# A change to a kernel

A Trainium2 kernel in raw Bass for eight cores. Each change is traced through the code before it is run; then its result is given, and at the end why.

## The inputs

From the reference program:

~~~python
kernel_name = 'mk_seq_postln_d2_jaxref_1024_30f440'
~~~

The reference program's inputs, by name, type and shape, before any split over the cores:

~~~text
L0_attn_x: float32 [8, 2048, 1024]
L0_attn_Wi: float32 [128, 1024]
L0_attn_bi: float32 [128]
L0_attn_Ws: float32 [128, 1024]
L0_attn_bs: float32 [128]
L0_attn_Wo: float32 [1024, 128]
L0_attn_bo: float32 [1024]
L0_attn_A: float32 [128, 128]
L0_attn_B: float32 [128, 128]
L0_attn_C: float32 [128, 128]
L0_ffn_gate_w: float32 [8, 1024]
L0_ffn_gate_b: float32 [8]
L0_ffn_w1: float32 [8, 1024, 4096]
L0_ffn_b1: float32 [8, 4096]
L0_ffn_w2: float32 [8, 4096, 1024]
L0_ffn_b2: float32 [8, 1024]
L1_attn_Wk: float32 [1024, 1024]
L1_attn_Wq: float32 [1024, 1024]
L1_attn_Wv: float32 [1024, 1024]
L1_attn_Wu: float32 [1024, 1024]
L1_attn_kln_w: float32 [64]
L1_attn_kln_b: float32 [64]
L1_attn_qln_w: float32 [64]
L1_attn_qln_b: float32 [64]
L1_ffn_W_r: float32 [1024, 1024]
L1_ffn_W_k: float32 [1024, 1024]
L1_ffn_W_v: float32 [1024, 1024]
L1_ffn_mu_r: float32 [1024]
L1_ffn_mu_k: float32 [1024]
~~~

## The kernel

This version passes the check below. Parts that the changes do not touch are left out, as marked.

~~~python
import numpy as np
import concourse.bass as bass
import concourse.mybir as mybir
from concourse.bass_utils import run_bass_kernel_spmd
F32 = mybir.dt.float32
BF16 = mybir.dt.bfloat16
I32 = mybir.dt.int32
U32 = mybir.dt.uint32
AF = mybir.ActivationFunctionType
ALU = mybir.AluOpType
AX = mybir.AxisListType
T = 2048
D = 1024
NE = 8
HEADS = 16
TS = 512
EPS = 1e-5
HALF = 1024
NHALF = 256
COPIED = [k % 2 == 0 and (k // 2) % 8 != 7 for k in range(NHALF)]
NCOPY = sum(COPIED)
KIND = [[K for K in range(2 * NHALF) if COPIED[K % NHALF] == c] for c in (False, True)]
TURN = {K: i for kind in KIND for i, K in enumerate(kind)}
YW = 2560
BLOB = {}
# ... lines 26 to 31 left out
NBLOB = _o
BBLOB = {"ident": 0, "tri": 128, "ones": 256, "maskA": 384, "maskB": 512, "blk": 640}
def build():
    nc = bass.Bass("TRN2", target_bir_lowering=False)
    def din(name, shape, dtype=F32):
        return nc.dram_tensor(name, list(shape), dtype, kind="ExternalInput").ap()
    def scratch(name, shape, dtype):
        return nc.dram_tensor(name, list(shape), dtype).ap()
# ... lines 40 to 51 left out
    out_d = nc.dram_tensor("out", [T, D], F32, kind="ExternalOutput").ap()
# ... lines 53 to 60 left out
    def place(name, shape, dtype, off):
        per = int(np.prod(shape[1:])) * mybir.dt.size(dtype)
        assert off % 32 == 0 and off + per <= 212832, (name, off, per)
        return nc.alloc_sbuf_tensor_at(name, list(shape), dtype, offset=base + off)[:]
    HT, YT, XE, RG, SM = 0, 65536, 147456, 163840, 188416
    blob = place("blob_s", [128, NBLOB], F32, SM + 16384)
    bblob = place("bblob_s", [128, 768], BF16, SM + 18816)
    def cst(name):
        a, b = BLOB[name]
        return blob[:, a:b]
    def bcst(name):
        return bblob[:, BBLOB[name]:BBLOB[name] + 128]
    identF, identB = cst("ident"), bcst("ident")
    tanh_bf = place("tanh_bf", [128, T], BF16, SM)
    u_bf = place("u_bf", [128, T], BF16, SM + 4096)
    sp_bf = place("sp_bf", [128, T], BF16, SM + 8192)
    spf = [place("spf0", [128, HALF], F32, YT + 32768), place("spf1", [128, HALF], F32, SM + 12288)]
    state = [place("state0", [128, HALF], BF16, YT + 36864),
             place("state1", [128, HALF], BF16, SM + 4096)]
    Mw = place("Mw", [128, D], BF16, SM + 20352)
    AT = place("AT_s", [128, 128], BF16, SM + 22400)
    BT = place("BT_s", [128, 128], BF16, SM + 22656)
    g12 = place("g12", [128, 2, 8, 2], F32, SM + 22912)
    gidx = place("gidx", [128, 8, 8], I32, SM + 24128)
    rpos = place("rpos", [128, 2, 16], I32, SM + 23168)
    ntab = place("ntab", [128, 2, 4, 8], I32, SM + 23296)
    bnst = place("bnst", [128, 8, 2, 6], F32, SM + 23552)
    mv = place("mv", [128, 8, 2], F32, SM + 23936)
    rstd = place("rstd", [128, 8], F32, SM + 24000)
    nmr = place("nmr", [128, 8], F32, SM + 24032)
    lnv = place("lnv", [128, 8], F32, SM + 24064)
    xTb = place("xTb", [128, 8, T], BF16, HT)
    WiB = place("WiB", [128, 8, 128], BF16, YT)
    WsB = place("WsB", [128, 8, 128], BF16, YT + 2048)
    Cb = place("Cb", [128, 128], BF16, YT + 4096)
    WoB = place("WoB", [128, D], BF16, YT + 4608)
    z8 = place("z8", [128, 8, D], F32, HT)
    x1b = place("x1b", [128, 8, D], BF16, HT + 32768)
    x1T = [place("x1T%d" % i, [128, 8, 128], F32, HT + 49152 + 4096 * i) for i in range(2)]
    xt = [place("xt%d" % i, [128, D], F32, HT + 57344 + 4096 * i) for i in range(2)]
    bo_bc = place("bo_bc", [128, D], F32, XE + 12288)
    GT = HT + 49152
    def gtile(name, i, shape):
        return place(name, [128] + shape, F32, GT + 256 * i)
    lg = gtile("lg", 0, [8, 8]); pp = gtile("pp", 1, [8, 8]); gsum = gtile("gsum", 2, [8, 1])
    grec = gtile("grec", 3, [8, 1]); top8 = gtile("top8", 4, [8, 8])
    idx8 = place("idx8", [128, 8, 8], U32, GT + 256 * 5)
    idf = gtile("idf", 6, [8, 2])
    oh = [gtile("oh0", 7, [8, 8]), gtile("oh1", 8, [8, 8])]
    msk = gtile("msk", 9, [8, 8])
    cum = gtile("cum", 10, [9, 8])
    mskb = place("mskb", [128, 64], BF16, GT + 256 * 12)
    cumb = place("cumb", [128, 72], BF16, GT + 256 * 12 + 128)
    rk = gtile("rk", 14, [8, 8])
    ncnt = place("ncnt", [128, 8], F32, GT + 256 * 15 - 0)
    scum = place("scum", [128, 8], F32, GT + 256 * 15 + 32)
    sexc = place("sexc", [128, 8], F32, GT + 256 * 15 + 64)
    tabf = place("tabf", [128, 4, 8], F32, GT + 256 * 15 + 96)
    rkt = gtile("rkt", 16, [8, 8]); prod = gtile("prod", 17, [8, 8])
    posf = gtile("posf", 18, [2, 8])
    grmx = gtile("grmx", 19, [8, 1])
    tab2 = place("tab2", [128, 2, 8], F32, GT + 256 * 20)
    half = place("half", [128, 8], I32, GT + 256 * 20 + 64)
    gixf = gtile("gixf", 21, [8, 8])
    hT = place("hT", [128, 32, 1024], BF16, HT)
    yT = place("yT", [128, 8, YW], F32, YT)
    xeT = place("xeT", [128, 8, 1024], BF16, XE)
    ring = [[place("ringf%d" % i, [128, 2048], BF16, RG + 4096 * i) for i in range(2)],
            [place("ringb%d" % i, [128, 2048], BF16, RG + 8192 + 4096 * i) for i in range(2)]]
    xst = place("xst", [128, 4, D], BF16, RG + 16384)
    ysb = [place("ysb%d" % i, [128, D], F32, XE + 4096 * i) for i in range(3)]
    cY1 = [place("cy1_0", [128, D], F32, SM), place("cy1_1", [128, D], F32, HT)]
    cY2 = [place("cy2_0", [128, D], F32, SM + 4096), place("cy2_1", [128, D], F32, HT + 4096)]
    cX1 = [place("cx1_0", [128, D], F32, SM + 8192), place("cx1_1", [128, D], F32, HT + 8192)]
    cXb = [place("cxb_0", [128, D], BF16, SM + 12288), place("cxb_1", [128, D], BF16, HT + 12288)]
    xT2 = place("xT2", [128, 8, T], BF16, 0)
    Vg = place("Vg", [128, 16, HEADS, 128], BF16, 32768)
    Qh = [[place("Qh%d_%d" % (i, h), [66, T], BF16, 98304 + (i * 4 + h) * 4096)
           for h in range(2)] for i in range(4)]
    Kh = [[place("Kh%d_%d" % (i, h), [66, T], BF16, 98304 + (i * 4 + 2 + h) * 4096)
           for h in range(2)] for i in range(4)]
    AO = 163904
    aoT = place("aoT", [128, 8, T], BF16, AO)
    WvB = place("WvB", [128, 8, D], BF16, AO)
    wst = [place("wst%d" % i, [128, 8, 128], F32, AO + 16384 + 4096 * i) for i in range(2)]
    wqkb = [place("wqkb%d" % i, [128, 8, 128], BF16, AO + 24576 + 2048 * i) for i in range(2)]
    wsum = place("wsum", [128, 16], F32, AO + 28672)
    wmean = [place("wmean%d" % i, [128, 16], F32, AO + 32832 + 64 * i) for i in range(2)]
    sqb = [place("sqb%d" % i, [128, TS], BF16, AO + 28736 + 1024 * i) for i in range(2)]
    rsb = [place("rsb%d" % i, [128, TS], BF16, AO + 30784 + 1024 * i) for i in range(2)]
    PT = [place("PT%d" % i, [128, 1024], BF16, 196672 + 2048 * i) for i in range(3)]
    mch = place("mch", [128, 16, 4], F32, 202816)
    mcol = place("mcol", [128, 16], F32, 203072)
    mhi = place("mhi", [16, 128], BF16, 203136)
    mlo = place("mlo", [16, 128], BF16, 203392)
    qtmp = [place("qtmp%d" % i, [128, TS], BF16, 198720 + 2048 * i) for i in range(2)]
    rl = place("rl", [128, TS], F32, SM + 22400 - 2048)
    WuB = place("WuB", [128, 8, D], BF16, 0)
    WrB = place("WrB", [128, 8, D], BF16, 16384)
    x3 = place("x3", [128, 16, D], F32, 32768)
    x3T = place("x3T", [128, 8, 2050], BF16, 98304)
    WkB = place("WkB", [128, 8, D], BF16, 131104)
    WvfB = place("WvfB", [128, 8, D], BF16, 147488)
    x3b = place("x3b", [128, D], BF16, 196672)
    dmx = place("dmx", [128, 8, TS], BF16, AO)
    xr = place("xr", [128, 8, TS], BF16, AO + 8192)
    xk = place("xk", [128, 8, TS], BF16, AO + 16384)
    ka = place("ka", [128, 8, TS], BF16, AO + 24576)
    rg = place("rg", [128, 4, D], BF16, 0)
    zo = [place("zo%d" % i, [128, D], F32, 8192 + 4096 * i) for i in range(2)]
    krl = [place("krl%d" % i, [128, TS], BF16, 196672 + 2048 + 1024 * i) for i in range(2)]
    ps_all = nc.psum_tensor("ps_all", [128, 4096], F32).__enter__()[:]
    ps_bf = ps_all.bitcast(BF16)
    def bank(i, n=1):
        return ps_all[:, i * TS:(i + n) * TS]
    def sem(name):
        return nc.alloc_semaphore(name=name)
    def ge(eng, s, n):
        if n > 0:
            eng.wait_ge(s, n)
    bar = sem("bar")
    def barrier(eng, n):
        eng.drain().then_inc(bar, 1)
        eng.wait_ge(bar, 5 * n)
    def regs_ap(t, ap, reg):
        x = t.lower_ap(ap)
        return mybir.PhysicalAccessPattern(ap=x.ap, offset=x.offset, dtype=x.dtype,
                                           memref=x.memref, memsetref=x.memsetref,
                                           shape_register=reg, bass_ap=x.bass_ap)
    def held(t, out, lhsT, rhs, start, stop, reg=None, shared=False):
        mov = t.lower_ap(rhs) if reg is None else regs_ap(t, rhs, reg)
        dst = t.lower_ap(out) if reg is None else regs_ap(t, out, reg)
        inst = mybir.InstMatmult(
            start_tensor_calc=start, stop_tensor_calc=stop, is_transpose=False,
            is_fmap_onezero=False, is_weight_onezero=False, tile_size=(128, 128),
            tile_position=(0, 0), ldweights=False,
            bass_skip_group_check=shared, name=nc.get_next_instruction_name(),
            engine=mybir.EngineType.PE, ins=[mov, t.lower_ap(lhsT)], outs=[dst])
        return t.add_instruction(inst)
    def set_extents(t, move_cls, n0, n1, one_r):
        slots = [one_r] * 16
        slots[4], slots[12] = n0, n1
        ids = [nc.lookup_reg("%s" % r.name).reg_id for r in slots]
        word = [178, 16] + [0] * 10 + [1, 2, 0, 0, 0, 1] + [0] * 14 + ids + [0] * 16
        uses = [mybir.RegisterAccess(regref=r.name, dtype=mybir.dt.int32) for r in slots]
        t.add_instruction(move_cls(
            name=nc.get_next_instruction_name(), engine=mybir.EngineType.PE,
            ins=[uses[0], uses[4], uses[12]], outs=[], isa_opcode=178, instr=word, verify=True,
            op_name="MoveShape", ant_isa_is_sequencer_only=True, shape_registers=[0, 1],
            dge=False, registers=uses))
    def free_address(eng, ins, value):
        head, last = ins.ins.outs[0].reg_ap_offset.rsplit("_", 1)
        for q in range(int(last) - 6, int(last) + 1):
            try:
                reg = nc.lookup_reg("%s_%d" % (head, q))
            except Exception:
                continue
            if reg.allocated:
                eng.free_register(type(value.val)("%s_%d" % (head, q), eng.engine))
# ... lines 220 to 242 left out
    def slot(K):
        return ring[COPIED[K % NHALF]][TURN[K] % 2]
    def wait_weights(t, K):
        t.wait_ge(wl[COPIED[K % NHALF]][TURN[K] % 2], 16 * (TURN[K] // 2 + 1))
    def wait_slot(eng, K):
        if TURN[K] >= 2:
            E, c = divmod(KIND[COPIED[K % NHALF]][TURN[K] - 2], 32)
            if c < 16:
                eng.wait_ge(hmm, 32 * E + 2 * c + 2)
            else:
                eng.wait_ge(ymm, 16 * E + c - 16 + 1)
    def first_two(P, copied):
        return [K for K in KIND[copied] if K // NHALF == P][:2]
    def cnt3(s, n):
        return (n - s + 2) // 3
    def tensor_program(t):
        def c_chunk(n):
            lo = n * TS
            cb = bank(6 + n % 2)
            t.matmul(cb, BT, u_bf[:, lo:lo + TS], start=True, stop=True)
            if n == 0:
                t.matmul(cb[:, 1:TS], AT, sp_bf[:, 0:TS - 1], start=False,
                         stop=True, skip_group_check=True).then_inc(mmc, 1)
            else:
                t.matmul(cb, AT, sp_bf[:, lo - 1:lo + TS - 1], start=False,
                         stop=True, skip_group_check=True).then_inc(mmc, 1)
        t.wait_ge(wsm, 96)
        for nt in range(4):
# ... lines 271 to 284 left out
        for j in range(2):
            mm = t.matmul(bank(4 + j), Cb, WoB[:, j * TS:(j + 1) * TS], start=True, stop=True)
        mm.then_inc(mmM, 1)
        t.wait_ge(evu, 4)
# ... lines 289 to 292 left out
        for s in range(1, HALF):
            t.wait_ge(act, s)
            held(t, bank(6 + s // TS)[:, s % TS:s % TS + 1], AT, tanh_bf[:, s - 1:s],
                 False, True, shared=True).then_inc(spe, 1)
        def scan_step(s):
            n = s // TS
            t.wait_ge(act, s)
            t.matmul(bank(6 + n % 2)[:, s % TS:s % TS + 1], AT, tanh_bf[:, s - 1:s],
                     start=False, stop=True, skip_group_check=True).then_inc(spe, 1)
        def route(P):
            t.wait_ge(stt, P + 1)
            for tt in range(8):
# ... lines 305 to 307 left out
                for j in range(2):
                    mm = t.matmul(bank(2 * (tt % 2) + j), state[P][:, lo:lo + 128],
                                  Mw[:, j * TS:(j + 1) * TS], start=True, stop=True)
                mm.then_inc(atm, 1)
            t.wait_ge(zev, 8 * P + 8)
            def gate_mm(tt):
                t.wait_ge(tev, 8 * P + tt + 1)
                for dk in range(8):
                    mm = t.matmul(bank(4)[:, tt * 8:tt * 8 + 8], x1T[tt % 2][:, dk, :],
                                  cst("gw")[:, dk * 8:dk * 8 + 8],
                                  start=(dk == 0), stop=(dk == 7))
                mm.then_inc(gmm, 1)
            for tt in range(8):
                n = 8 * P + tt
                t.wait_ge(x1r, n + 1)
                ge(t, tev, n - 1)
                ps = bank(2 * (tt % 2), 2)
                for dk in range(8):
                    mm = t.transpose(ps[:, dk * 128:(dk + 1) * 128],
                                     z8[:, tt, dk * 128:(dk + 1) * 128], identF)
                mm.then_inc(ttx, 1)
# ... lines 329 to 331 left out
            t.wait_ge(gch, 28 * P + 13)
            t.matmul(bank(5)[:, 0:64], bcst("tri"), mskb, start=True, stop=False)
            t.matmul(bank(5)[:, 0:64], bcst("ones"), cumb[:, 0:64], start=False, stop=True)
            t.matmul(bank(5)[:, 64:72], bcst("ones"), cumb[:, 64:72], start=True,
                     stop=True).then_inc(rmm, 1)
        r0, r1 = t.shape_register(0), t.shape_register(1)
        n0, n1 = t.alloc_register("n0"), t.alloc_register("n1")
# ... lines 339 to 342 left out
        def experts(P):
            step = [HALF]
            def hook(w):
                if P == 0 and w % 4 == 3:
                    scan_step(step[0])
                    step[0] += 1
            def xe_tile(E, j):
                J = 8 * E + j
                t.wait_ge(xg[j % 4], 16 * (J // 4 + 1))
                ge(t, xel, J - 1)
                ps = ps_bf[:, (2 + j % 2) * D:(3 + j % 2) * D]
                for dk in range(8):
                    mm = t.transpose(ps[:, dk * 128:(dk + 1) * 128],
                                     xst[:, j % 4, dk * 128:(dk + 1) * 128], identB)
                mm.then_inc(xtp, 1)
            for j in range(8):
                xe_tile(8 * P, j)
            for e in range(8):
                E = 8 * P + e
# ... lines 362 to 406 left out
        def tail(P):
            for j in range(16):
                if j >= 2:
                    t.wait_ge(yca if j % 2 == 0 else ycv, 8 * P + j // 2)
                ps = bank(2 * (j % 2), 2)
                for ob in range(8):
                    mm = t.transpose(ps[:, ob * 128:(ob + 1) * 128],
                                     yT[:, ob, j * 128:(j + 1) * 128], identF)
                mm.then_inc(ttr, 1)
# ... lines 416 to 432 left out
    def scalar_program(a):
# ... lines 434 to 443 left out
        def scan_step(s):
            if s > 0:
                a.wait_ge(spe, s)
            a.activation(tanh_bf[:, s:s + 1], bank(6 + (s // TS) % 2)[:, s % TS:s % TS + 1],
                         AF.Tanh).then_inc(act, 1)
# ... lines 449 to 465 left out
        def evict(n, tt):
            a.wait_ge(ttx, n + 1)
            ge(a, gmm, n - 1)
            a.activation(x1T[tt % 2].rearrange("p a b -> p (a b)"), bank(2 * (tt % 2), 2),
                         AF.Copy).then_inc(tev, 1)
        def experts(P):
            step = [HALF]
            def steps(k):
                if P == 0:
                    for _ in range(k):
                        scan_step(step[0])
                        step[0] += 1
            for e in range(8):
                E = 8 * P + e
# ... lines 480 to 503 left out
        def tail(P):
            for j in range(0, 16, 2):
                J = 16 * P + j
                a.wait_ge(ttr, J + 1)
                ge(a, yst[J % 3], 16 * (J // 3))
                a.activation(ysb[J % 3], bank(0, 2), AF.Copy).then_inc(yca, 1)
        def comb(n):
            b = n % 2 if n >= 8 else 0
            a.wait_ge(cva, n + 1)
            a.activation(lnv[:, 0:1], mv[:, 0, 1:2], AF.Ln, bias=cst("eps")).then_inc(clg, 1)
            a.wait_ge(clg, n + 1)
            a.activation(rstd[:, 0:1], lnv[:, 0:1], AF.Exp, scale=-0.5).then_inc(crs, 1)
            a.wait_ge(cnm, n + 1)
            a.activation(cX1[b], cX1[b], AF.Identity, bias=nmr[:, 0:1],
                         scale=rstd[:, 0:1]).then_inc(cx2, 1)
# ... lines 519 to 535 left out
    def vector_program(v):
# ... lines 537 to 571 left out
            def nxt(ins):
                ins.then_inc(gch, 1)
                k[0] += 1
                v.wait_ge(gch, k[0])
# ... lines 576 to 646 left out
        def experts(P):
            def xe_tile(E, j):
                v.wait_ge(xtp, 8 * E + j + 1)
                v.tensor_copy(out=xeT[:, :, j * 128:(j + 1) * 128],
                              in_=ps_bf[:, (2 + j % 2) * D:(3 + j % 2) * D].rearrange(
                                  "p (c q) -> p c q", c=8)).then_inc(xel, 1)
            for j in range(8):
                xe_tile(8 * P, j)
            for e in range(8):
                E = 8 * P + e
# ... lines 657 to 666 left out
        def tail(P):
            for j in range(1, 16, 2):
                J = 16 * P + j
                v.wait_ge(ttr, J + 1)
                ge(v, yst[J % 3], 16 * (J // 3))
                v.tensor_copy(out=ysb[J % 3], in_=bank(2, 2)).then_inc(ycv, 1)
# ... lines 673 to 716 left out
    def sync_program(s):
# ... lines 718 to 720 left out
        def load_copy(K):
            wait_slot(s, K)
            i = TURN[K] % NCOPY
            if K < NHALF:
                s.wait_ge(cw[i % 4], 16 * (i // 4 + 1))
            s.dma_start(out=slot(K), in_=wb_d[i]).then_inc(wl[1][TURN[K] % 2], 16)
# ... lines 727 to 739 left out
        def experts(P):
            for e in range(8):
                E = 8 * P + e
                for c in range(32):
# ... lines 744 to 747 left out
                    K = 32 * E + c
                    if COPIED[K % NHALF] and K not in first_two(P, True):
                        load_copy(K)
            if P == 1:
                comb_store(7)
        def tail(P):
            for j in range(16):
                J = 16 * P + j
                s.wait_ge(yca if j % 2 == 0 else ycv, 8 * P + j // 2 + 1)
                s.dma_start(out=ys_d[P][j * 128:(j + 1) * 128, :],
                            in_=ysb[J % 3]).then_inc(yst[J % 3], 16)
            for i in range(3):
                s.wait_ge(yst[i], 16 * cnt3(i, 16 * (P + 1)))
        def comb_load(n):
            b = n % 2 if n >= 8 else 0
            k = n if n < 8 else (n - 8) // 2 + (8 if b == 0 else 0)
            ge(s, x2s[b], 16 * k)
            s.dma_start(out=cX1[b], in_=x1_d[n * 128:(n + 1) * 128, :]).then_inc(gxl[b], 16)
        def comb_store(n):
            b = n % 2 if n >= 8 else 0
            s.wait_ge(cx2, n + 1)
            s.wait_ge(cxb, n + 1)
            s.dma_start(out=x2_d[n * 128:(n + 1) * 128, :], in_=cX1[b]).then_inc(x2s[b], 16)
            s.dma_start(out=x2b_d[n * 128:(n + 1) * 128, :], in_=cXb[b]).then_inc(x2bs[b], 16)
        for K in first_two(0, True):
            load_copy(K)
        barrier(s, 1)
# ... lines 775 to 777 left out
        barrier(s, 3)
        for K in first_two(1, True):
            load_copy(K)
        tail(0)
# ... lines 782 to 800 left out
    def gpsimd_program(g):
# ... lines 802 to 810 left out
        def cast(i):
            if i >= 4:
                g.wait_ge(cw[i % 4], 16 * (i // 4))
            g.dma_start(out=wb_d[i], in_=w_d[KIND[True][i]]).then_inc(cw[i % 4], 16)
        def load_cast(K):
            wait_slot(g, K)
            g.dma_start(out=slot(K), in_=w_d[K % NHALF]).then_inc(wl[0][TURN[K] % 2], 16)
# ... lines 818 to 833 left out
        def gather(n):
            b = n % 2 if n >= 8 else 0
            ge(g, cz, 2 * n - (2 if n > 8 else 0))
            for q, dst in ((0, cY1[b]), (1, cY2[b])):
                g.indirect_dma_start(
                    out=dst, out_offset=None, in_=ys_d[n // 8][:, :],
                    in_offset=bass.IndirectOffsetOnAxis(
                        ap=rpos[:, n // 8, q * 8 + n % 8:q * 8 + n % 8 + 1],
                        axis=0)).then_inc(gyl[b], 16)
        def rows(E, j):
            P, e = E // 8, E % 8
            J = 8 * E + j
            ge(g, xtp, J - 3)
            g.indirect_dma_start(
                out=xst[:, j % 4, :], out_offset=None, in_=xs_d[P][:, :],
                in_offset=bass.IndirectOffsetOnAxis(ap=gidx[:, e, j:j + 1],
                                                    axis=0)).then_inc(xg[j % 4], 16)
        def experts(P):
            for j in range(8):
                rows(8 * P, j)
            for e in range(8):
                E = 8 * P + e
                for c in range(32):
                    K = 32 * E + c
                    if not COPIED[K % NHALF] and K not in first_two(P, False):
                        load_cast(K)
                    if c == 3 and e < 7:
# ... lines 861 to 888 left out
    wvl = sem("wv_loaded"); vmm = sem("v_mm"); vea = sem("v_evicted_act"); ved = sem("v_evicted_dve")
    one = sem("ones_set"); mcs = sem("max_cleared"); qsc = sem("q_scaled")
    wsl = [sem("wsl0"), sem("wsl1")]; wcs = sem("w_colsum"); wcm = sem("w_mean"); wcd = sem("w_centred")
    pmm = sem("p_mm"); sqd = sem("sq_done"); vvm = sem("var_mm"); lnd = sem("var_ln")
    rsd = sem("rstd_done"); qnr = sem("qk_norm"); qkr = sem("qk_ready")
    amm = sem("a_mm"); mxd = sem("max_done"); mcr = sem("row_max"); mtr = sem("max_transposed")
    mhr = sem("mhi_ready"); mlr = sem("mlo_ready"); mdl = sem("max_rows")
    smm = sem("s_mm"); xpd = sem("exp_done"); pvd = sem("pv_done"); rcl = sem("sum_log"); rcd = sem("recip")
    nrd = sem("head_out")
    wul = sem("wu_loaded"); wrl = sem("wr_loaded"); wkl = sem("wk_loaded"); wvfl = sem("wvf_loaded")
    wum = sem("wu_mm"); x2r = [sem("x2r%d" % i) for i in range(4)]; zwd = sem("z3_made"); z3s = sem("z3_stats")
    z3a = sem("z3_aggr"); l3l = sem("l3_log"); l3r = sem("l3_rstd"); l3n = sem("l3_nmr")
    x3r = sem("x3_ready"); x3t = sem("x3_transposed"); x3ea = sem("x3T_act"); x3ed = sem("x3T_dve")
    dmr = sem("diff_ready"); xrr = sem("xr_ready"); xkr = sem("xk_ready")
    frm = sem("r_mm"); fre = sem("r_ready"); fkm = sem("k_mm"); fkr = sem("k_relu")
    fke = sem("k_ready"); fvm = sem("fv_mm"); fz = sem("z4_gated"); fz2 = sem("z4_made")
    f4s = sem("z4_stats"); f4a = sem("z4_aggr"); f4l = sem("l4_log"); f4r = sem("l4_rstd")
    f4n = sem("l4_nmr"); fo = sem("out_ready"); fst = [sem("fst0"), sem("fst1")]
    AIDX = [(qt, c) for qt in range(16) for c in range(qt // 4 + 1)]
    UNITS = []
    for j_ in range(4):
        for k_ in range(0, 4 * j_ + 4, 2):
            UNITS.append((j_, k_, k_ >= 4 * j_))
    XC = []
    for u_ in UNITS:
        XC.append((XC[-1] if XC else 0) + (2 if u_[2] else 1))
    NX = XC[-1]
    J_END = [max(i for i, u in enumerate(UNITS) if u[0] == j_) for j_ in range(4)]
    def xcount(U):
        return NX * (U // 20) + XC[U % 20]
    def first_slot(m):
        return range(2 * (m - 12), 2 * (m - 11)) if 12 <= m < 32 else range(0)
    def a_bank(h, i):
        return (6 if h % 8 == 0 else 0) + i % 2
    def a_slot(i):
        return range(40 * i // 16, 40 * (i + 1) // 16) if i < 16 else range(0)
    def layer1_tensor(t):
        t.wait_ge(wvl, 16)
        for tt in range(16):
            t.wait_ge(x2l[tt // 4], 16)
            if tt >= 2:
                t.wait_ge(vea if tt % 2 == 0 else ved, tt // 2)
            for j in range(2):
                for dk in range(8):
                    mm = t.matmul(bank(2 * (tt % 2) + j), xT2[:, dk, tt * 128:(tt + 1) * 128],
                                  WvB[:, dk, j * TS:(j + 1) * TS],
                                  start=(dk == 0), stop=(dk == 7))
            mm.then_inc(vmm, 1)
        t.wait_ge(vea, 8)
        t.wait_ge(ved, 8)
        def var_mm(m):
            t.wait_ge(sqd, m + 1)
            ge(t, rsd, m - 1)
            t.matmul(bank(4 + m % 2), bcst("blk"), sqb[m % 2], start=True,
                     stop=True).then_inc(vvm, 1)
        def project(hf):
            for m in range(32 * hf, 32 * hf + 32):
                sl, nt = m // 4, m % 4
                t.wait_ge(wcd, sl + 1)
                ge(t, qnr, m - 3)
                for dk in range(8):
                    mm = t.matmul(bank(m % 4), wqkb[sl % 2][:, dk, :],
                                  xT2[:, dk, nt * TS:(nt + 1) * TS],
                                  start=(dk == 0), stop=(dk == 7))
                mm.then_inc(pmm, 1)
                if m > 32 * hf:
                    var_mm(m - 1)
                if m == 32 * hf + 12:
                    t.wait_ge(qkr, 64 * hf + 16)
                for i in first_slot(m - 32 * hf):
                    a_chunk(8 * hf, i)
            var_mm(32 * hf + 31)
            t.wait_ge(qnr, 32 * hf + 32)
            t.wait_ge(qkr, 64 * hf + 64)
        def a_chunk(h, i):
            qt, c = AIDX[i]
            a = 40 * h + i
            gi, hl = (h // 2) % 4, h % 2
            ab = bank(a_bank(h, i))
            last = c == qt // 4
            w = (qt % 4 + 1) * 128 if last else TS
            ge(t, mxd, a - 1)
            if i == 0:
                ge(t, mlr, h)
            mm = t.matmul(ab[:, 0:w], Qh[gi][hl][0:64, qt * 128:(qt + 1) * 128],
                          Kh[gi][hl][0:64, c * TS:c * TS + w], start=True, stop=not last)
            if last:
                mm = t.matmul(ab[:, w - 128:w], identB, bcst("maskA"),
                              start=False, stop=True)
            mm.then_inc(amm, 1)
        def a_rows(h):
            t.wait_ge(mcr, h + 1)
            t.transpose(bank(0)[0:16, 0:128], mcol, identF).then_inc(mtr, 1)
        def s_unit(h, i):
            U = 20 * h + i
            j, k0, diag = UNITS[i]
            gi, hl = (h // 2) % 4, h % 2
            if U >= 2:
                t.wait_ge(xpd, xcount(U - 2))
            if i == 0:
                t.wait_ge(mdl, 32 * (h + 1))
            for x in range(2):
                kt = k0 + x
                c0 = (kt - 4 * j) * 128 if diag else 0
                ps = bank(2 + 2 * (U % 2) + x)
                mm = t.matmul(ps[:, c0:TS], Kh[gi][hl][0:66, kt * 128:(kt + 1) * 128],
                              Qh[gi][hl][0:66, j * TS + c0:(j + 1) * TS],
                              start=True, stop=not diag)
                if diag:
                    mm = t.matmul(ps[:, c0:c0 + 128], identB, bcst("maskB"), start=False,
                                  stop=True)
            mm.then_inc(smm, 1)
        def pv_unit(h, i):
            U = 20 * h + i
            j, k0, diag = UNITS[i]
            jj = 4 * h + j
            t.wait_ge(xpd, xcount(U))
            if k0 == 0:
                ge(t, nrd, jj - 1)
            for x in range(2):
                kt = k0 + x
                c0 = (kt - 4 * j) * 128 if diag else 0
                mm = t.matmul(bank(6 + jj % 2)[:, c0:TS], Vg[:, kt, h, :],
                              PT[U % 3][:, x * TS + c0:(x + 1) * TS],
                              start=(kt == 0), stop=(kt == 4 * j + 3))
            mm.then_inc(pvd, 1)
        t.wait_ge(one, 9)
        for hf in range(2):
            if hf == 1:
                t.wait_ge(nrd, 32)
                t.wait_ge(xpd, 8 * NX)
                t.wait_ge(mlr, 8)
            project(hf)
            a_rows(8 * hf)
            for h in range(8 * hf, 8 * hf + 8):
                more = h % 8 != 7
                for i in range(20):
                    s_unit(h, i)
                    if more:
                        for x in a_slot(i):
                            a_chunk(h + 1, x)
                        if i == 17:
                            a_rows(h + 1)
                    if i > 0:
                        pv_unit(h, i - 1)
                pv_unit(h, 19)
        t.wait_ge(wul, 16)
        t.wait_ge(nrd, 64)
        t.wait_ge(xpd, 16 * NX)
        def x3_transpose(tt):
            t.wait_ge(x3r, tt + 1)
            if tt >= 2:
                t.wait_ge(x3ea if tt % 2 == 0 else x3ed, tt // 2)
            ps = bank(4 + 2 * (tt % 2), 2)
            for c in range(8):
                mm = t.transpose(ps[:, c * 128:(c + 1) * 128], x3[:, tt, c * 128:(c + 1) * 128],
                                 identF)
            mm.then_inc(x3t, 1)
        for tt in range(16):
            ge(t, zwd, tt - 1)
            for j in range(2):
                for g in range(8):
                    mm = t.matmul(bank(2 * (tt % 2) + j), aoT[:, g, tt * 128:(tt + 1) * 128],
                                  WuB[:, g, j * TS:(j + 1) * TS],
                                  start=(g == 0), stop=(g == 7))
            mm.then_inc(wum, 1)
            if tt >= 2:
                x3_transpose(tt - 2)
        x3_transpose(14)
        x3_transpose(15)
        t.wait_ge(x3ea, 8)
        t.wait_ge(x3ed, 8)
        t.wait_ge(wrl, 16)
        t.wait_ge(wkl, 16)
        t.wait_ge(wvfl, 16)
        for b in range(4):
            t.wait_ge(xrr, b + 1)
            for i in range(4):
                n = 4 * b + i
                if i < 2:
                    ge(t, fz, 4 * b + i - 1 if b > 0 else 0)
                    ge(t, fz, 4 * b)
                t.wait_ge(zwd, 16)
                ge(t, fre, n - 1)
                for j in range(2):
                    for c in range(8):
                        mm = t.matmul(bank(2 * (i % 2) + j), xr[:, c, i * 128:(i + 1) * 128],
                                      WrB[:, c, j * TS:(j + 1) * TS],
                                      start=(c == 0), stop=(c == 7))
                mm.then_inc(frm, 1)
            t.wait_ge(xkr, b + 1)
            for cp in range(8):
                ge(t, fke, 8 * b + cp - 1)
                for c in range(8):
                    mm = t.matmul(bank(4 + cp % 2), WkB[:, c, cp * 128:(cp + 1) * 128],
                                  xk[:, c, :], start=(c == 0), stop=(c == 7))
                mm.then_inc(fkm, 1)
            t.wait_ge(fke, 8 * (b + 1))
            t.wait_ge(fre, 4 * (b + 1))
            for i in range(4):
                n = 4 * b + i
                ge(t, fz, n - 1)
                for j in range(2):
                    for c in range(8):
                        mm = t.matmul(bank(2 * (i % 2) + j), ka[:, c, i * 128:(i + 1) * 128],
# ... lines 1094 to 1096 left out
    def layer1_scalar(a):
# ... lines 1098 to 1101 left out
        def rstd_of(m):
            a.wait_ge(vvm, m + 1)
            a.activation(bank(4 + m % 2), bank(4 + m % 2), AF.Ln,
                         bias=cst("eps")).then_inc(lnd, 1)
            a.wait_ge(lnd, m + 1)
            ge(a, qnr, m - 1)
            a.activation(rsb[m % 2], bank(4 + m % 2), AF.Exp, scale=-0.5).then_inc(rsd, 1)
        def project(hf):
            for m in range(32 * hf, 32 * hf + 32):
                a.wait_ge(pmm, m + 1)
                ge(a, vvm, m - 1)
                a.activation(sqb[m % 2], bank(m % 4), AF.Square).then_inc(sqd, 1)
                if m > 32 * hf:
                    rstd_of(m - 1)
            rstd_of(32 * hf + 31)
        def recip(h, j):
            jj = 4 * h + j
            a.wait_ge(pvd, 20 * h + J_END[j] + 1)
            ge(a, nrd, jj)
            a.activation(rl[0:64, :], bank(6 + jj % 2)[64:128, :], AF.Ln).then_inc(rcl, 1)
            a.wait_ge(rcl, jj + 1)
            a.activation(rl[0:64, :], rl[0:64, :], AF.Exp, scale=-1.0).then_inc(rcd, 1)
        for hf in range(2):
            project(hf)
            for h in range(8 * hf, 8 * hf + 8):
                for i, (j, k0, diag) in enumerate(UNITS):
                    U = 20 * h + i
# ... lines 1129 to 1132 left out
                    sb = 2 + 2 * (U % 2)
                    a.wait_ge(smm, U + 1)
                    ge(a, pvd, U - 2)
                    if diag:
                        for x in range(2):
                            c0 = (k0 + x - 4 * j) * 128
                            a.activation(PT[U % 3][:, x * TS + c0:(x + 1) * TS],
                                         bank(sb + x)[:, c0:TS], AF.Exp).then_inc(xpd, 1)
                    else:
                        a.activation(PT[U % 3], bank(sb, 2), AF.Exp).then_inc(xpd, 1)
            recip(8 * hf + 7, 3)
        def apply3(tt):
            i = tt % 8
            a.wait_ge(z3a, tt + 1)
            ge(a, l3n, tt - 7)
            a.activation(lnv[:, i:i + 1], mv[:, i, 1:2], AF.Ln, bias=cst("eps")).then_inc(l3l, 1)
            a.wait_ge(l3l, tt + 1)
            a.activation(rstd[:, i:i + 1], lnv[:, i:i + 1], AF.Exp, scale=-0.5).then_inc(l3r, 1)
            a.wait_ge(l3n, tt + 1)
            a.activation(x3[:, tt, :], x3[:, tt, :], AF.Identity, bias=nmr[:, i:i + 1],
                         scale=rstd[:, i:i + 1]).then_inc(x3r, 1)
        def evict3(tt):
            a.wait_ge(x3t, tt + 1)
            a.activation(x3T[:, :, 1 + tt * 128:1 + (tt + 1) * 128],
                         bank(4 + 2 * (tt % 2), 2).rearrange("p (c q) -> p c q", c=8),
                         AF.Copy).then_inc(x3ea, 1)
# ... lines 1159 to 1163 left out
        def apply4(n):
            i = n % 2
            a.wait_ge(f4a, n + 1)
            a.activation(lnv[:, i:i + 1], mv[:, i, 1:2], AF.Ln, bias=cst("eps")).then_inc(f4l, 1)
            a.wait_ge(f4l, n + 1)
            a.activation(rstd[:, i:i + 1], lnv[:, i:i + 1], AF.Exp, scale=-0.5).then_inc(f4r, 1)
            a.wait_ge(f4n, n + 1)
            a.activation(zo[i], zo[i], AF.Identity, bias=nmr[:, i:i + 1],
                         scale=rstd[:, i:i + 1]).then_inc(fo, 1)
# ... lines 1173 to 1184 left out
    def layer1_vector(v):
# ... lines 1186 to 1190 left out
        for tt in range(1, 16, 2):
            v.wait_ge(vmm, tt + 1)
            v.tensor_copy(out=Vg[:, tt, :, 0:64],
                          in_=bank(2, 2).rearrange("p (h s) -> p h s", s=64)).then_inc(ved, 1)
        def centre(sl):
            p = sl % 2
            w3 = wst[p].rearrange("p a (h s) -> p (a h) s", s=64)
            v.wait_ge(wsl[p], 16 * (sl // 2 + 1))
            ge(v, wcm, sl)
            v.reduce_sum(wsum.rearrange("p (a o) -> p a o", o=1), w3, AX.X).then_inc(wcs, 1)
            v.wait_ge(wcs, sl + 1)
            ge(v, wcd, sl - 1)
            v.tensor_scalar_mul(wmean[sl % 2], wsum, -1.0 / 64).then_inc(wcm, 1)
        def scale(m):
            which = (m // 4) % 2
            v.wait_ge(rsd, m + 1)
            ge(v, qkr, 2 * m - 2)
            v.scalar_tensor_tensor(qtmp[m % 2], bank(m % 4),
                                   cst("qlw" if which == 0 else "klw"), rsb[m % 2],
                                   ALU.mult, ALU.mult).then_inc(qnr, 1)
        def shift(m):
            sl, nt = m // 4, m % 4
            gi, which = (sl // 2) % 4, sl % 2
            dst = (Qh, Kh)[which][gi]
            bb = cst("qlb" if which == 0 else "klb")
            v.wait_ge(qnr, m + 1)
            for x in range(2):
                lo = 64 * x
                v.tensor_scalar_add(dst[x][0:64, nt * TS:(nt + 1) * TS],
                                    qtmp[m % 2][lo:lo + 64, :],
                                    bb[lo:lo + 64, :]).then_inc(qkr, 1)
        def project(hf):
            m0 = 32 * hf
            centre(8 * hf)
            centre(8 * hf + 1)
            for m in range(m0, m0 + 34):
                sl, nt = m // 4, m % 4
                if m < m0 + 32 and nt == 0 and sl % 8 != 0 and sl % 8 != 7:
                    centre(sl + 1)
                for i in first_slot(m - m0):
                    a_max(8 * hf, i)
# ... lines 1232 to 1235 left out
        def a_max(h, i):
            qt, c = AIDX[i]
            a = 40 * h + i
            w = (qt % 4 + 1) * 128 if c == qt // 4 else TS
            v.wait_ge(amm, a + 1)
            v.reduce_max(mch[:, qt, c:c + 1], bank(a_bank(h, i))[:, 0:w], AX.X).then_inc(mxd, 1)
        def a_rowmax(h):
            v.wait_ge(mxd, 40 * (h + 1))
            ge(v, mtr, h)
            v.reduce_max(mcol, mch, AX.X).then_inc(mcr, 1)
        def a_rows(h):
            v.wait_ge(mtr, h + 1)
            ge(v, mdl, 32 * h)
            v.tensor_scalar_mul(mhi, bank(0)[0:16, 0:128], -1.0).then_inc(mhr, 1)
            v.wait_ge(mhr, h + 1)
            v.scalar_tensor_tensor(mlo, bank(0)[0:16, 0:128], -1.0, mhi, ALU.mult,
                                   ALU.subtract).then_inc(mlr, 1)
        def normalise(h, j):
            jj = 4 * h + j
            g, hl = h // 2, h % 2
            acc = bank(6 + jj % 2)
            v.wait_ge(pvd, 20 * h + J_END[j] + 1)
            v.wait_ge(rcd, jj + 1)
            v.tensor_tensor(aoT[hl * 64:(hl + 1) * 64, g, j * TS:(j + 1) * TS], acc[0:64, :],
                            rl[0:64, :], ALU.mult).then_inc(nrd, 1)
        for hf in range(2):
# ... lines 1262 to 1278 left out
            normalise(8 * hf + 7, 3)
        v.wait_ge(smm, 320)
        v.memset(x3T[:, :, 0:1], 0.0).then_inc(mcs, 1)
        def evict3(tt):
            v.wait_ge(x3t, tt + 1)
            v.tensor_copy(out=x3T[:, :, 1 + tt * 128:1 + (tt + 1) * 128],
                          in_=bank(4 + 2 * (tt % 2), 2).rearrange("p (c q) -> p c q",
                                                                  c=8)).then_inc(x3ed, 1)
        for tt in range(16):
            i = tt % 8
            v.wait_ge(wum, tt + 1)
            v.wait_ge(x2r[tt // 4], 64)
            v.tensor_tensor(x3[:, tt, :], bank(2 * (tt % 2), 2), x3[:, tt, :],
                            ALU.add).then_inc(zwd, 1)
            v.wait_ge(zwd, tt + 1)
            v.bn_stats(bnst[:, i, 0, :], x3[:, tt, 0:TS]).then_inc(z3s, 1)
            v.bn_stats(bnst[:, i, 1, :], x3[:, tt, TS:D]).then_inc(z3s, 1)
            v.wait_ge(z3s, 2 * tt + 2)
            v.bn_aggr(mv[:, i, :], bnst[:, i, :, :]).then_inc(z3a, 1)
            v.wait_ge(z3a, tt + 1)
            v.wait_ge(l3r, tt + 1)
            ge(v, x3r, tt - 7)
            v.scalar_tensor_tensor(nmr[:, i:i + 1], mv[:, i, 0:1], -1.0, rstd[:, i:i + 1],
                                   ALU.mult, ALU.mult).then_inc(l3n, 1)
            if tt >= 3 and tt % 2 == 1:
                evict3(tt - 2)
        evict3(15)
        v.wait_ge(x3ed, 8)
        v.wait_ge(x3ea, 8)
        v.wait_ge(mcs, 2)
        for b in range(4):
            lo = b * TS
            v.wait_ge(dmr, b + 1)
            ge(v, frm, 4 * b)
            for c in range(8):
                op = v.scalar_tensor_tensor(xr[:, c, :], dmx[:, c, :], cst("mur")[:, c:c + 1],
                                            x3T[:, c, lo:lo + TS], ALU.mult, ALU.add)
            v.drain().then_inc(xrr, 1)
            ge(v, fkm, 8 * b)
            for c in range(8):
                op = v.scalar_tensor_tensor(xk[:, c, :], dmx[:, c, :], cst("muk")[:, c:c + 1],
                                            x3T[:, c, lo:lo + TS], ALU.mult, ALU.add)
            v.drain().then_inc(xkr, 1)
            ge(v, fvm, 4 * b)
            for cp in range(8):
                v.wait_ge(fkr, 8 * b + cp + 1)
                v.tensor_tensor(ka[:, cp, :], krl[cp % 2], bank(4 + cp % 2),
                                ALU.mult).then_inc(fke, 1)
            for i in range(4):
                n = 4 * b + i
                k = n % 2
                v.wait_ge(fvm, n + 1)
                v.wait_ge(fre, n + 1)
                ge(v, fst[k], 16 * (n // 2))
                v.tensor_tensor(zo[k], bank(2 * (i % 2), 2), rg[:, i, :],
                                ALU.mult).then_inc(fz, 1)
                v.wait_ge(fz, n + 1)
                v.tensor_tensor(zo[k], zo[k], x3[:, n, :], ALU.add).then_inc(fz2, 1)
                v.wait_ge(fz2, n + 1)
                v.bn_stats(bnst[:, k, 0, :], zo[k][:, 0:TS]).then_inc(f4s, 1)
                v.bn_stats(bnst[:, k, 1, :], zo[k][:, TS:D]).then_inc(f4s, 1)
                v.wait_ge(f4s, 2 * n + 2)
                ge(v, fo, n - 1)
                v.bn_aggr(mv[:, k, :], bnst[:, k, :, :]).then_inc(f4a, 1)
                v.wait_ge(f4a, n + 1)
                v.wait_ge(f4r, n + 1)
                v.scalar_tensor_tensor(nmr[:, k:k + 1], mv[:, k, 0:1], -1.0, rstd[:, k:k + 1],
                                       ALU.mult, ALU.mult).then_inc(f4n, 1)
    def layer1_sync(s):
        for i in range(4):
            s.dma_start_transpose(out=xT2[:, :, i * TS:(i + 1) * TS],
                                  in_=x2b_d[i * TS:(i + 1) * TS, :]).then_inc(x2l[i], 16)
        for sl in range(16):
            ge(s, wcd, sl - 1)
            if sl == 8:
                s.wait_ge(pmm, 32)
            s.dma_start(out=wst[sl % 2].rearrange("p a b -> p (a b)"),
                        in_=wqk_d[sl]).then_inc(wsl[sl % 2], 16)
            if sl in (9, 15):
                for h in range(8 * (sl // 15), 8 * (sl // 15) + 8):
                    gi, hl = (h // 2) % 4, h % 2
                    s.wait_ge(mlr, h + 1)
                    s.dma_start(out=Qh[gi][hl][64:65, :], in_=mhi).then_inc(mdl, 16)
                    s.dma_start(out=Qh[gi][hl][65:66, :], in_=mlo).then_inc(mdl, 16)
        s.wait_ge(pvd, 320)
        for tt in range(16):
            s.dma_start(out=x3[:, tt, :],
                        in_=x2_d[tt * 128:(tt + 1) * 128, :]).then_inc(x2r[tt // 4], 16)
        for n in range(16):
            s.wait_ge(fo, n + 1)
            s.dma_start(out=out_d[n * 128:(n + 1) * 128, :], in_=zo[n % 2]).then_inc(fst[n % 2], 16)
        s.wait_ge(fst[0], 128)
        s.wait_ge(fst[1], 128)
    def layer1_gpsimd(g):
        g.dma_start(out=WvB.rearrange("p a b -> p (a b)"), in_=wv_d).then_inc(wvl, 16)
        def centre(sl):
            p = sl % 2
            g.wait_ge(wcm, sl + 1)
            ge(g, pmm, 4 * (sl - 1))
            g.tensor_tensor(
                out=wqkb[p].rearrange("p a (h s) -> p (a h) s", s=64),
                in0=wst[p].rearrange("p a (h s) -> p (a h) s", s=64),
                in1=wmean[p].rearrange("p (a o) -> p a o", o=1).to_broadcast([128, 16, 64]),
                op=ALU.add).then_inc(wcd, 1)
        for i in range(4):
            for h in range(2):
                g.memset(Kh[i][h][64:66, :], 1.0).then_inc(one, 1)
        g.wait_ge(one, 8)
        g.memset(Vg[:, :, :, 64:128], 1.0).then_inc(one, 1)
        for sl in range(16):
            centre(sl)
        g.wait_ge(pmm, 64)
        g.dma_start(out=WuB.rearrange("p a b -> p (a b)"), in_=wu_d).then_inc(wul, 16)
        g.dma_start(out=WrB.rearrange("p a b -> p (a b)"), in_=wr_d).then_inc(wrl, 16)
        g.wait_ge(smm, 320)
        g.dma_start(out=WkB.rearrange("p a b -> p (a b)"), in_=wk_d).then_inc(wkl, 16)
        g.dma_start(out=WvfB.rearrange("p a b -> p (a b)"), in_=wvf_d).then_inc(wvfl, 16)
        g.wait_ge(wum, 16)
        g.wait_ge(x3ea, 8)
        g.wait_ge(x3ed, 8)
        g.wait_ge(mcs, 2)
        for b in range(4):
            lo = b * TS
            ge(g, xkr, b)
            g.tensor_tensor(out=dmx, in0=x3T[:, :, 1 + lo:1 + lo + TS],
                            in1=x3T[:, :, lo:lo + TS], op=ALU.subtract).then_inc(dmr, 1)
    with nc.Block() as block:
        @block.tensor
        def _(t):
            tensor_program(t)
        @block.scalar
        def _(a):
            scalar_program(a)
        @block.vector
        def _(v):
            vector_program(v)
        @block.sync
        def _(s):
            sync_program(s)
        @block.gpsimd
        def _(g):
            gpsimd_program(g)
    return nc
def _prep_shared(i):
    import ml_dtypes
    f32 = np.float32
    bf = ml_dtypes.bfloat16
    C = np.ascontiguousarray
    def A(k):
        return np.asarray(i[k], f32)
    def rows(w):
        return C(w.reshape(8, 128, -1).transpose(1, 0, 2).reshape(128, -1))
    d = {}
    d["wi"] = rows(A("L0_attn_Wi").T)
    d["ws"] = rows(A("L0_attn_Ws").T)
    d["WoT"] = C(A("L0_attn_Wo").T)
    d["AT"] = C(A("L0_attn_A").T)
    d["BT"] = C(A("L0_attn_B").T)
    d["C"] = C(A("L0_attn_C"))
    d["bo"] = C(np.broadcast_to(A("L0_attn_bo")[None, :], (128, D)))
    w1 = A("L0_ffn_w1").reshape(8, 8, 128, 16, 256).transpose(0, 3, 2, 1, 4)
    w2 = A("L0_ffn_w2").reshape(8, 2, 16, 128, 8, 128).transpose(0, 4, 1, 3, 2, 5)
    d["wexp"] = C(np.concatenate([w1.reshape(8, 16, 128, 2048), w2.reshape(8, 16, 128, 2048)],
                                 axis=1).reshape(NHALF, 128, 2048))
    q = np.arange(128)
    one = np.ones((128, 1), f32)
    parts = {
        "bi": A("L0_attn_bi").reshape(128, 1), "bs": A("L0_attn_bs").reshape(128, 1),
        "b1": A("L0_ffn_b1").reshape(8, 32, 128).transpose(2, 0, 1).reshape(128, 256),
        "b2": A("L0_ffn_b2").reshape(8, 8, 128).transpose(2, 0, 1).reshape(128, 64),
        "ident": np.eye(128, dtype=f32),
        "iota": one * np.arange(8, dtype=f32),
        "pj": q[:, None] + 128.0 * np.arange(8)[None, :],
        "gb": one * A("L0_ffn_gate_b")[None, :],
        "mur": A("L1_ffn_mu_r").reshape(8, 128).T, "muk": A("L1_ffn_mu_k").reshape(8, 128).T,
        "qlw": np.tile(A("L1_attn_qln_w").reshape(64, 1), (2, 1)),
        "qlb": np.tile(A("L1_attn_qln_b").reshape(64, 1), (2, 1)),
        "klw": np.tile(A("L1_attn_kln_w").reshape(64, 1), (2, 1)),
        "klb": np.tile(A("L1_attn_kln_b").reshape(64, 1), (2, 1)),
        "gw": rows(A("L0_ffn_gate_w").T), "eps": one * f32(EPS),
    }
    blob = np.zeros((128, NBLOB), f32)
    for n, (a, b) in BLOB.items():
        blob[:, a:b] = parts[n]
    d["blob"] = blob
# ... lines 1464 to 1494 left out
~~~

## The check

Each version is built for the chip and then run in the instruction-level simulator with its race detector on. The run must end, and the outputs must be finite and agree with the reference within bounds. A version can fail by a data race, a semaphore race, a deadlock, NaN or inf, wrong values, a read of memory that it has not written, or a refusal by the build. The simulator fills memory that was never written with NaN and refuses most reads of bytes that still belong to an earlier tile. The race detector takes semaphore waits and drains, with what follows from them, as order. Queue order serves between TensorE's matmuls and transposes, except in the row-tile case below; on another engine it does not order a compute instruction's write after an earlier compute instruction's read, whatever the distance. It also counts as data races, when nothing orders them, two engines on one PSUM bank and 32-partition quadrant, reads included; two matmuls from different row tiles of one tiling mode into one bank and quadrant; and two Pool instructions in which different Q7 cores both read or both write the same 16 partitions, the cores being counted from each operand's start partition. A wait on an engine's compute instruction covers its earlier compute instructions. Most reads of SBUF or PSUM bytes last written under another tensor's name are refused, padding included.

## Change 1, to the kernel above

~~~diff
--- before.py
+++ after.py
@@ -135,9 +135,9 @@
     cXb = [place("cxb_0", [128, D], BF16, SM + 12288), place("cxb_1", [128, D], BF16, HT + 12288)]
     xT2 = place("xT2", [128, 8, T], BF16, 0)
     Vg = place("Vg", [128, 16, HEADS, 128], BF16, 32768)
-    Qh = [[place("Qh%d_%d" % (i, h), [66, T], BF16, 98304 + (i * 4 + h) * 4096)
+    Qh = [[place("Qh%d_%d" % (i, h), [128, T], BF16, 98304 + (i * 4 + h) * 4096)
            for h in range(2)] for i in range(4)]
-    Kh = [[place("Kh%d_%d" % (i, h), [66, T], BF16, 98304 + (i * 4 + 2 + h) * 4096)
+    Kh = [[place("Kh%d_%d" % (i, h), [128, T], BF16, 98304 + (i * 4 + 2 + h) * 4096)
            for h in range(2)] for i in range(4)]
     AO = 163904
     aoT = place("aoT", [128, 8, T], BF16, AO)
@@ -970,8 +970,8 @@
             ge(t, mxd, a - 1)
             if i == 0:
                 ge(t, mlr, h)
-            mm = t.matmul(ab[:, 0:w], Qh[gi][hl][0:64, qt * 128:(qt + 1) * 128],
-                          Kh[gi][hl][0:64, c * TS:c * TS + w], start=True, stop=not last)
+            mm = t.matmul(ab[:, 0:w], Qh[gi][hl][:, qt * 128:(qt + 1) * 128],
+                          Kh[gi][hl][:, c * TS:c * TS + w], start=True, stop=not last)
             if last:
                 mm = t.matmul(ab[:, w - 128:w], identB, bcst("maskA"),
                               start=False, stop=True)
@@ -991,8 +991,8 @@
                 kt = k0 + x
                 c0 = (kt - 4 * j) * 128 if diag else 0
                 ps = bank(2 + 2 * (U % 2) + x)
-                mm = t.matmul(ps[:, c0:TS], Kh[gi][hl][0:66, kt * 128:(kt + 1) * 128],
-                              Qh[gi][hl][0:66, j * TS + c0:(j + 1) * TS],
+                mm = t.matmul(ps[:, c0:TS], Kh[gi][hl][:, kt * 128:(kt + 1) * 128],
+                              Qh[gi][hl][:, j * TS + c0:(j + 1) * TS],
                               start=True, stop=not diag)
                 if diag:
                     mm = t.matmul(ps[:, c0:c0 + 128], identB, bcst("maskB"), start=False,
@@ -1012,9 +1012,10 @@
                               PT[U % 3][:, x * TS + c0:(x + 1) * TS],
                               start=(kt == 0), stop=(kt == 4 * j + 3))
             mm.then_inc(pvd, 1)
-        t.wait_ge(one, 9)
+        t.wait_ge(one, 17)
         for hf in range(2):
             if hf == 1:
+                t.wait_ge(one, 25)
                 t.wait_ge(nrd, 32)
                 t.wait_ge(xpd, 8 * NX)
                 t.wait_ge(mlr, 8)
@@ -1358,6 +1359,7 @@
                 for h in range(8 * (sl // 15), 8 * (sl // 15) + 8):
                     gi, hl = (h // 2) % 4, h % 2
                     s.wait_ge(mlr, h + 1)
+                    s.wait_ge(one, 17 if h < 8 else 25)
                     s.dma_start(out=Qh[gi][hl][64:65, :], in_=mhi).then_inc(mdl, 16)
                     s.dma_start(out=Qh[gi][hl][65:66, :], in_=mlo).then_inc(mdl, 16)
         s.wait_ge(pvd, 320)
@@ -1382,10 +1384,17 @@
                 op=ALU.add).then_inc(wcd, 1)
         for i in range(4):
             for h in range(2):
-                g.memset(Kh[i][h][64:66, :], 1.0).then_inc(one, 1)
-        g.wait_ge(one, 8)
+                g.memset(Kh[i][h][64:128, :], 1.0).then_inc(one, 1)
+                g.memset(Qh[i][h][64:128, :], 0.0).then_inc(one, 1)
+        g.wait_ge(one, 16)
         g.memset(Vg[:, :, :, 64:128], 1.0).then_inc(one, 1)
-        for sl in range(16):
+        for sl in range(8):
+            centre(sl)
+        for h in range(8):
+            g.wait_ge(smm, 20 * (h + 1))
+            g.memset(Qh[h // 2][h % 2][64:66, :], 0.0).then_inc(one, 1)
+        g.wait_ge(one, 25)
+        for sl in range(8, 16):
             centre(sl)
         g.wait_ge(pmm, 64)
         g.dma_start(out=WuB.rearrange("p a b -> p (a b)"), in_=wu_d).then_inc(wul, 16)
~~~

### Trace

1. Hunks in order.
   - The `Qh`/`Kh` tiles go from `[66, T]` to `[128, T]` at the same offsets.
   - `a_chunk` takes K = 128 rows where it took 64.
   - `s_unit` takes K = 128 where it took 66.
   - The tensor program waits `one` 17 where it waited 9, and waits `one` 25 when `hf == 1`.
   - The sync program waits `one` 17 or 25 before the max-row DMAs.
   - Pool sets `Kh[64:128]` to 1 and `Qh[64:128]` to 0 (16 increments of `one`), then `Vg` (the 17th). It runs centres 0..7, eight memsets of `Qh[..][64:66]` (18..25), then centres 8..15.

2. Space. `place` counts bytes per partition: T × 2 = 4096 before and after. The last tile starts at 98304 + 15 × 4096 = 159744 and ends at 163840, below AO = 163904. Nothing grows along the partition, and 128 partitions is the maximum, so the tiles are legal. Partitions 66..127 of those columns now belong to Qh/Kh.

3. Who writes the new rows under these names? `g.memset(Kh[i][h][64:128, :], 1.0)` and its Qh twin cover all 2048 columns of rows 64..127. `shift` writes `dst[x][0:64, ...]`, rows 0..63. The union is all 128 rows, so no row read by the wider matmuls is left as NaN. The tensor program waits `one` 17 before `project(0)`, which holds the first `a_chunk` (m = 12, after `qkr` 16).

4. Values in the first half. In `a_chunk(0, i)`, rows 64..127 contribute 0 × 1 = 0, so the row maxima are those of K = 64. In `s_unit(0, i)`, Q rows 64 and 65 hold mhi and mlo, K there is 1, and rows 66..127 give 0. The sum equals the old K = 66 sum.

5. Can a max-row DMA land in Qh while `a_chunk` of the same head still reads rows 64 and 65, which it did not read before? For head h the sync program has `s.wait_ge(mlr, h + 1)`. The chain behind it: `mlr` follows `mhr` and `mtr`; `a_rows(h)` on the tensor engine waits `mcr` h + 1; `a_rowmax` waits `mxd` 40(h + 1); each `a_max` waits `amm`. All 40 chunks of head h have therefore completed. For h = 0 that is `amm` 40 before the DMA. While `s_unit(h)` runs, `a_chunk(h + 1)` reads another tile, whose rows stay zero until `mlr` h + 2. No overlap.

6. The DMA against the first memset: a write after a write from another engine. `s.wait_ge(one, 17 ...)` orders it. Sync reaches that line at sl = 9, and `one` 17 depends only on Pool's opening memsets and on nothing sync does later.

7. Values in the second half. Head 8 reuses `Qh[0][0]`, since gi = (8 // 2) % 4 = 0 and hl = 0; head 15 reuses `Qh[3][1]`. Rows 64 and 65 hold old maxima from heads 0..7 and would corrupt `a_chunk`. Pool clears `Qh[h // 2][h % 2][64:66, :]` for h = 0..7, which maps to exactly these eight tiles. Rows 66..127 were never overwritten and stay 0; the Kh rows stay 1. Tensor waits `one` 25 before `project(1)`, so every chunk there sees zeros.

8. Is each clear ordered after its readers and the earlier DMA? For h = 0, Pool waits `smm` 20, for h = 3 `smm` 80, for h = 7 `smm` 160. `smm` increments once per `s_unit`, so 20(h + 1) covers all of head h, and the chunks of head h stand earlier in the same queue. Tensor waited `mdl` 32(h + 1) before head h, so both DMAs into that tile had landed. The DMAs for h ≥ 8 wait `one` 25. Both sides hold.

9. Deadlock: Pool now stalls between centre 7 and centre 8 until `smm` 160. Does the first half need centre 8?
   - Vector's `project` skips `centre(sl + 1)` when `sl % 8 == 7`, so in the first half it makes centres 0..7 only.
   - Tensor in `project(0)` waits `wcd` up to 8 (m = 31, sl = 7), given by centres 0..7.
   - Sync at sl = 8 waits `wcd` 7 and `pmm` 32; at sl = 9 it waits `wcd` 8. Both are met. It then serves the eight DMA pairs that `mdl` needs. Only sl = 10 waits `wcd` 9.
   - Heads 0..7 thus proceed, `smm` reaches 160, `one` reaches 25 and `project(1)` starts.
   - Pool's centre 8 waits `wcm` 9 from vector's `centre(8)`, whose `wsl[0]` came from sync at sl = 8. Vector's `centre(9)` needs only `wcd` 8.

   No cycle. At sl = 15 the wait for 25 is already satisfied in order.

10. Semaphore `one`. All printed increments are Pool's. `g.wait_ge(one, 16)` needs all 16 opening memsets, and the 17th is issued after it. The 18th comes after `smm` 20, itself after tensor's wait for 17, so 17 is always met by the same set. 25 needs every increment. A late wait for 17 by sync (h = 7) only finds a larger value. No ambiguity.

11. Pool cores. A memset starting at partition 64 uses core 0 on partitions 64..79, whereas a 128-partition instruction uses core 4 there. The Trainium skill's GPSIMD page warns that consecutive Pool instructions are not a barrier between cores. Three boundaries:
   - Opening memsets to `Vg`: `g.wait_ge(one, 16)` stands between. Among themselves all sixteen start at 64 with the same mapping.
   - `centre(7)` to the first clear: `smm` 20 follows tensor's wait on `wcd` 8, which covers centre 7 and every earlier compute instruction on Pool.
   - Last clear to `centre(8)`: `g.wait_ge(one, 25)`.

   All three are separated.

12. Layer 0 leftovers. The Qh memsets newly touch columns from 98304 and others, where `yT` and `ysb0`/`ysb1` lived. The handover lines of gpsimd_program and sync_program are left out. What is printed: `tail` waits every `yst`, which implies the ysb reads and, through `ttr`, the `yT` reads are done. Pool's half-1 gathers read the `ys_d` that those stores wrote. The old Kh memsets already covered `ysb2`. Nothing printed opens a race here.

13. The later users `x3T`, `WkB` and `WvfB` share these columns. Their writers wait `smm` 320 or later, after tensor's wait on `one` 25 and all its reads of Qh/Kh. Ordered.

14. Operand legality. The matmul operands start at partition 0 with K = 128. A Pool memset of SBUF at partition 64 for 64 rows fits the 128. Accumulation groups and banks are unchanged, and `a_chunk` now shares the full row tile with the `identB` matmul, which removes a row-tile mix. Writes to rows 0..63 by `shift` and to 64..65 by Pool touch different partitions.

15. Weighing. No fault was found on the printed lines. The riskiest new access is `a_chunk` of heads 8..15 reading Qh rows 64 and 65 that held old maxima. The eight clears after `smm` 20(h + 1), with `t.wait_ge(one, 25)`, close it. The stall of Pool before centre 8 closes on vector's skip at `sl % 8 == 7`. The forecast is a pass, with a small remainder for the unseen handover between layers.

Verdict before the run: it passes the check (chance of passing: 90 in 100).

### Result

The version passed the check.

## Why change 1 passed

A near version failed with a data race:

~~~text
RaceCondition: Serialization hazard (Pool instruction with Q7 core 0 writing SBUF partitions 64-79 then Pool instruction with Q7 core 4 writing SBUF partitions 64-79): the earlier instruction is Pool instruction #656 and engine Pool is only synchronized with Pool instructions through #648 when the current instruction issues; two Q7 cores both reading, or both writing, the same 16 SBUF partitions at the same time can corrupt data and hang the Pool engine (seen on trn2 hardware). Make the Pool engine wait for the earlier instruction's completion before it issues the current one.
Earlier instruction:
[cut]
~~~

From that version to this one:

~~~diff
--- before.py
+++ after.py
@@ -1394,4 +1394,5 @@
             g.wait_ge(smm, 20 * (h + 1))
             g.memset(Qh[h // 2][h % 2][64:66, :], 0.0).then_inc(one, 1)
+        g.wait_ge(one, 25)
         for sl in range(8, 16):
             centre(sl)
~~~

The easiest place to break is Pool's turn from the clears to `centre(8)`. Each clear, `g.memset(Qh[h // 2][h % 2][64:66, :], 0.0)`, starts at partition 64, so core 0 writes there. `centre(8)` writes `wqkb[p]` over 128 partitions from 0, so core 4 writes 64-79. The waits of `centre(8)` do not cover the clears: `wcm` 9 comes from vector's `centre(8)`, which waits for no clear, and `pmm` 28 is already met in the first half. `g.wait_ge(smm, 20 * (h + 1))` orders only what precedes that clear.

`g.wait_ge(one, 25)` closes it: 16 + 1 + 8 = 25 counts every clear.

The near version lacks exactly that line. Its message names core 0 then core 4 on 64-79, with #656 unsynchronized and Pool covered only through #648; #649 to #656 are eight instructions, as many as the clears, so #656 fits the last clear, and the next Pool write from partition 0 is `centre(8)`. Counting cores from the operand's start comes from the check and the message. The Trainium skill's GPSIMD page says consecutive Pool instructions are no barrier between cores. In the second half, the new reads of Qh rows 64 and 65 by `a_chunk` are kept right by these clears and `t.wait_ge(one, 25)`.

On a chip. No chip run of this version is shown, and a pass in the simulator leaves that open.

The trace in hindsight. The forecast was right. Step 11 decided it: it named "Last clear to `centre(8)`: `g.wait_ge(one, 25)`", the very line whose removal gave the near version's race. Recounted: 163840 bytes at the end of the last tile, 40 chunks per head, `smm` 20, 80 and 160, and `one` 16 + 1 + 8 = 25 all agree with the code. Step 12 rested on left-out lines for the handover from layer 0; the pass settles that doubt for the simulator only. It likewise agrees with steps 7 and 8 on stale maxima and with step 9 that there is no cycle.

To carry over. When Pool instructions with different start partitions are added between others, map the Q7 cores for each pair that shares partitions, and check that a Pool wait or drain covers the earlier one's completion, directly or through another engine's wait as `smm` 20 does for centre 7, and does not cover only older work.
